# A change to a kernel

A Trainium2 kernel in raw Bass. Each change is traced through the code before it is run; then its result is given, and at the end why.

## The inputs

From the reference program:

~~~python
kernel_name = 'mk_dlrm_tower_d1_rec_r8_baf3f6'
~~~

The reference program's inputs, by name, type and shape:

~~~text
dense_ctx: float32 [512, 16]
ids: int32 [512, 39]
tbl_0: float32 [125000, 16]
tbl_1: float32 [1250, 16]
tbl_2: float32 [125000, 16]
tbl_3: float32 [125000, 16]
tbl_4: float32 [1000, 16]
tbl_5: float32 [1000, 16]
tbl_6: float32 [1000, 16]
tbl_7: float32 [12500, 16]
tbl_8: float32 [125000, 16]
tbl_9: float32 [125000, 16]
tbl_10: float32 [125000, 16]
tbl_11: float32 [1000, 16]
tbl_12: float32 [1250, 16]
tbl_13: float32 [12500, 16]
tbl_14: float32 [125000, 16]
tbl_15: float32 [125000, 16]
tbl_16: float32 [1000, 16]
tbl_17: float32 [1250, 16]
tbl_18: float32 [12500, 16]
tbl_19: float32 [1250, 16]
tbl_20: float32 [1250, 16]
tbl_21: float32 [1250, 16]
tbl_22: float32 [12500, 16]
tbl_23: float32 [125000, 16]
tbl_24: float32 [12500, 16]
tbl_25: float32 [12500, 16]
tbl_26: float32 [1000, 16]
tbl_27: float32 [1250, 16]
tbl_28: float32 [1000, 16]
tbl_29: float32 [12500, 16]
tbl_30: float32 [1000, 16]
tbl_31: float32 [1000, 16]
tbl_32: float32 [125000, 16]
tbl_33: float32 [125000, 16]
tbl_34: float32 [1000, 16]
tbl_35: float32 [1250, 16]
tbl_36: float32 [125000, 16]
tbl_37: float32 [12500, 16]
tbl_38: float32 [12500, 16]
W_top1: float32 [272, 512]
b_top1: float32 [512]
W_top2: float32 [512, 256]
b_top2: float32 [256]
W_top3: float32 [256, 1]
L0_rec_W0: float32 [128, 1521]
L0_rec_W1: float32 [128, 4992]
~~~

## The kernel

This version passes the check below. Parts that the changes do not touch are left out, as marked.

~~~python
from contextlib import ExitStack
import numpy as np
import concourse.bass as bass
from concourse import mybir
F32 = mybir.dt.float32
F32R = mybir.dt.float32r
I32 = mybir.dt.int32
ALU = mybir.AluOpType
ACT = mybir.ActivationFunctionType
P = 128
B, F, D, H = 512, 39, 16, 128
M1, M2, DENSE = 512, 256, 16
TILES = B // P
CB = 512 // D
COLS = P // CB
ALL = TILES * COLS
NG, GB = 4, 8
GF = F + 1
CHUNKS = 6
LEFT = F * (F + 1) // 2 - CHUNKS * P
STEPS = 4
SLOTS = COLS * STEPS
END = ALL * STEPS
SIZES = [125000, 1250, 125000, 125000, 1000, 1000, 1000, 12500, 125000, 125000, 125000, 1000, 1250, 12500,
         125000, 125000, 1000, 1250, 12500, 1250, 1250, 1250, 12500, 125000, 12500, 12500, 1000, 1250, 1000,
         12500, 1000, 1000, 125000, 125000, 1000, 1250, 125000, 12500, 12500]
ROWS_A, SPAN_A = 1000, 8
KEYS_A = ROWS_A // SPAN_A
NS = 8
NL = F - NS
WIDE = [NL + 1] + [NL] * (TILES - 1)
FIELDS_A = [f for f in range(F) if SIZES[f] == ROWS_A][0:NS]
ORDER = [f for f in range(F) if f not in FIELDS_A] + FIELDS_A
WA = SPAN_A * D
LOOKUPS = sum(WIDE)
PER_COL = WIDE[0] // COLS
LAST = STEPS - 1
E = B - P
LROWS = 96
LO = 64
ROWS = LO + F
SEL_ROWS = 112
BUFS = 3
DIRECT = BUFS
PER = P // WIDE[0]
MARKS = 2 + SPAN_A + 1
PIECES = [(t, f) for t in range(TILES) for f in range(WIDE[t] - NL, NS)]
G_START = [14, 14, 14, 12]
G_SPREAD = [(0, 2), (2, 3), (3, 5), (5, 6), (6, 8), (8, 10), (10, 11), (11, 13), (13, 14), (14, 16)]
G_DENSE = [(i, i + 2) for i in range(0, 16, 2)]
G_STEPS = [G_SPREAD, G_SPREAD, G_DENSE, G_DENSE[0:4]]
Z_STEPS = 5
LATE_COLS = 6
def base_fields():
    extra = list(range(LEFT, LEFT + P - 3 * F))
    return [p % 32 for p in range(96)] + [32 + (p % 7) for p in range(21)] + extra
def pair_tables():
    base = base_fields()
    want = [CHUNKS * base.count(v) + (v < LEFT) for v in range(F)]
    out = [{v} | {(v + s) % F for s in range(1, F // 2 + 1)} for v in range(F)]
    while True:
        over = [v for v in range(F) if len(out[v]) > want[v]]
        if not over:
            break
        came, queue = {over[0]: None}, [over[0]]
# ... lines 66 to 76 left out
    left = {v: sorted(out[v] - {v})[0] for v in range(LEFT)}
    rest = {v: sorted(out[v] - ({left[v]} if v in left else set())) for v in range(F)}
    partner = [[rest[base[p]].pop(0) for p in range(P)] for _ in range(CHUNKS)]
    return partner, left
def base_step(k):
    return STEPS * (k - 1) + (1 if k <= LATE_COLS else 0)
def split_step(k):
    return base_step(k) - (1 if k <= LATE_COLS else 2)
BASE_AT = {base_step(k): k for k in range(1, ALL)}
SPLIT_X_AT = {split_step(k): k for k in range(1, ALL)}
TURN_AT = {STEPS * (k + 1) + (1 if k + 2 <= LATE_COLS else 0): k for k in range(ALL)}
def t_uses():
    uses = [("base", 0)]
    for n in range(END + 1):
        if n in BASE_AT:
            uses.append(("base", BASE_AT[n]))
        if n in TURN_AT:
            uses.append(("xT", TURN_AT[n]))
    return uses
T_USES = t_uses()
def t_count(use):
    return T_USES.index(use) + 1
def lookups_of(k):
    t, c = divmod(k, COLS)
    first = sum(WIDE[0:t])
    return first + c * PER_COL, first + min((c + 1) * PER_COL, WIDE[t])
def rows_at(t):
    return sum(WIDE[0:t]) * P * D
SPLITS = {10: (0, 0, P), 26: (1, 0, P), 42: (2, 0, P), 54: (3, 0, P // 2), 58: (3, P // 2, P)}
HOT_AT = {2: 2, 6: 3}
def splits_done(t, p):
    return list(SPLITS.values()).index((t, p, P if t < TILES - 1 or p > 0 else P // 2)) + 1
def grams(n):
    for t in range(TILES):
        i = n - t * SLOTS - G_START[t]
        if 0 <= i < len(G_STEPS[t]):
            return [t * SLOTS + g for g in range(*G_STEPS[t][i])]
    return []
def layer2_at(n):
    for t in range(TILES - 1):
        i = n - t * SLOTS - G_START[t] - len(G_STEPS[t])
        if 0 <= i < Z_STEPS:
            return t, i * F // Z_STEPS, (i + 1) * F // Z_STEPS
    return None
def z_tile(n):
    for t in range(TILES - 1):
        if n == t * SLOTS + G_START[t] + len(G_STEPS[t]) + Z_STEPS:
            return t
    return None
def build(nc, small_ids, ids, keys, tables_a, marks, dense3, sel, ident, w0a, w0b, w1, wt1, wt1d3, wt2, wt3, b1,
          b2, tables, out):
    ctx = ExitStack()
    with ctx:
        def sb(name, shape, dt=F32):
            return ctx.enter_context(nc.sbuf_tensor(name, shape, dt))
        def ps(name, shape):
            return ctx.enter_context(nc.psum_tensor(name, shape, F32))
        def sem(name):
            return ctx.enter_context(nc.semaphore(name))
        rows_dram = nc.dram_tensor("rows_dram", (LOOKUPS, P, D), F32, kind="Internal")
        small_dram = nc.dram_tensor("small_dram", (B, NS, D), F32, kind="Internal")
        e_dram = nc.dram_tensor("e_dram", (B, D, 2 * GF), F32, kind="Internal")
        ids_sb = sb("ids_sb", [P, 2 * LOOKUPS], I32)
        index_sb = sb("index_sb", [P, LOOKUPS], I32)
        rows_sb = sb("rows_sb", [P, LOOKUPS, D])
        rows_hi = sb("rows_hi", [P, PER_COL, D], F32R)
        rows_lo = sb("rows_lo", [P, PER_COL, D], F32R)
        x_f = sb("x_f", [F, BUFS, 512])
        embT = sb("embT", [ROWS, 2, 512], F32R)
        emb_rows = sb("emb_rows", [P, WIDE[0] * D])
        emb_small = sb("emb_small", [P, TILES, NS * D])
        emb_split = sb("emb_split", [P, D, 2 * GF])
        sel_r = sb("sel_r", [SEL_ROWS, (CHUNKS + 2) * P], F32R)
# ... lines 150 to 157 left out
        x1_sb = sb("x1_sb", [P, 2, 512])
        x1T_hi = sb("x1T_hi", [P, COLS, NG, H], F32R)
        x1T_lo = sb("x1T_lo", [P, COLS, NG, H], F32R)
        e_diag = [sb(f"e_diag{i}", [P, GB, NG, 2 * GF], F32R) for i in range(COLS)]
        gram_sb = sb("gram_sb", [P, GF, P])
        z1T = sb("z1T", [P, B])
# ... lines 164 to 170 left out
        b2_sb = sb("b2_sb", [P, M2 // P])
        marks_sb = sb("marks_sb", [P, MARKS + NS])
        small_ids_sb = sb("small_ids_sb", [P, len(PIECES)], I32)
        place = sb("place", [P, len(PIECES)], I32)
# ... lines 175 to 183 left out
        prod_lo_flat = prod_lo[:, :, :, :].rearrange("p s a n -> p (s a n)")
        hot = [prod_lo_flat[0:KEYS_A, 0:NS * P], prod_lo_flat[0:KEYS_A, NS * P:2 * NS * P],
               x1T_hi_flat[0:KEYS_A, 2 * 512:], x1T_hi_flat[0:KEYS_A, 2 * 512:]]
        apart = x1T_lo_flat[0:KEYS_A, 2 * 512:]
        w0a_sb = prod[:, 0, :, :].rearrange("p a n -> p (a n)")[:, 0:(CHUNKS + 1) * H]
        w0b_sb = prod[:, 1, :, :].rearrange("p a n -> p (a n)")[:, 0:(CHUNKS + 1) * H]
# ... lines 190 to 194 left out
        def four_of_e(x):
            return x.rearrange("p s a n -> p (s a n)")[:, 0:4 * E].rearrange("p (k n) -> p k n", n=E)
# ... lines 197 to 205 left out
        sel_ps = [ps(f"sel_ps{i}", [P, 2, 512]) for i in range(2)]
        xt_pair = ps("xt_ps", [P, 2, 512])
        x1_ps, t_ps = xt_pair[:, 0, :], xt_pair[:, 1, :]
        gz_pair = ps("gz_ps", [P, 2, 512])
        gz_ps = [gz_pair[:, i, :] for i in range(2)]
        z_ps = gz_ps[1]
        h1_ps = [sel_ps[m // 2][:, m % 2, 0:E] for m in range(M1 // P)]
        h2_ps = [x1_ps[:, 0:E], sel_ps[0][:, 0, 0:E]]
        y_ps = sel_ps[0][0:1, 1, :]
        h1_late_ps, h2_late_ps = sel_ps[1][:, 0, :], sel_ps[1][:, 1, 0:M2]
        ids_in = sem("ids_in")
        index_ready = sem("index_ready")
        consts_in = sem("consts_in")
        dense_in = sem("dense_in")
        w1_in = sem("w1_in")
        tower_in = sem("tower_in")
        keys_in = sem("keys_in")
        small_a_in = sem("small_a_in")
        looked_up = [sem(f"looked_up{k}") for k in range(ALL)]
        small_stored = [sem(f"small_stored{t}") for t in range(TILES)]
        rows_stored = [sem(f"rows_stored{k}") for k in range(ALL)]
        x_in = [sem(f"x_in{i}") for i in range(BUFS)]
        x_small_in = [sem(f"x_small_in{i}") for i in range(BUFS)]
        rows_hi_done = sem("rows_hi_done")
        rows_lo_done = sem("rows_lo_done")
        x_hi_done = sem("x_hi_done")
        x_lo_done = sem("x_lo_done")
        emb_in = sem("emb_in")
        pick_ready = sem("pick_ready")
        keys_ready = sem("keys_ready")
        spread_done = sem("spread_done")
        hot_first_done = sem("hot_first_done")
        hot_done = sem("hot_done")
        apart_done = sem("apart_done")
        found_done = sem("found_done")
        picked_done = sem("picked_done")
        small_done = sem("small_done")
        sel_ready = sem("sel_ready")
        w0_sum = sem("w0_sum")
        w0_hi_done = sem("w0_hi_done")
        w0_ready = sem("w0_ready")
        diag_zero = sem("diag_zero")
        emb_hi_done = sem("emb_hi_done")
# ... lines 249 to 258 left out
        x1_taken = sem("x1_taken")
        diag_in = [sem(f"diag_in{i}") for i in range(COLS)]
        g_done = sem("g_done")
        g_taken = sem("g_taken")
# ... lines 263 to 282 left out
        block = ctx.enter_context(nc.Block())
        @block.sync
        def _(sp):
            def store_small(t):
                first = WIDE[t] - NL
                sp.wait_ge(small_done, t + 1)
                sp.dma_start(small_dram[t * P:(t + 1) * P, first:, :],
                             emb_small[:, t, first * D:].rearrange("p (f d) -> p f d", d=D)).then_inc(small_stored[t], 16)
            def store_rows(k):
                first, end = lookups_of(k)
                sp.wait_ge(looked_up[k], 16 * (end - first))
                sp.dma_start(rows_dram[first:end, :, :].rearrange("l p d -> p l d"), rows_sb[:, first:end, :]
                             ).then_inc(rows_stored[k], 16)
            def load_small(k):
                t, cols = k // COLS, slice(k * CB, (k + 1) * CB)
                if k >= BUFS:
                    sp.wait_ge(x_lo_done, k - BUFS + 1)
                sp.wait_ge(small_stored[t], 16)
                sp.dma_start(x_f[WIDE[t]:F, k % BUFS, :].rearrange("f (s d) -> f s d", d=D),
                             small_dram[cols, WIDE[t] - NL:, :].rearrange("s f d -> f s d")
                             ).then_inc(x_small_in[k % BUFS], 16)
            def load_x(k):
                t, c = divmod(k, COLS)
                n = WIDE[t]
                sp.wait_ge(rows_stored[k], 16)
                for f0, f1 in ((0, 16), (16, n)):
                    rows = bass.AP(rows_dram, rows_at(t) + (c * CB * n + f0) * D, [[D, f1 - f0], [n * D, CB], [1, D]])
                    sp.dma_start(x_f[f0:f1, k % BUFS, :].rearrange("f (s d) -> f s d", d=D), rows
                                 ).then_inc(x_in[k % BUFS], 16)
            def load_emb(t, p0, p1):
                n = WIDE[t]
                for k in range(t * COLS + p0 // CB, t * COLS + p1 // CB):
                    sp.wait_ge(rows_stored[k], 16)
                if t > 0:
                    sp.wait_ge(emb_lo_done, 2 * t)
                rows = bass.AP(rows_dram, rows_at(t) + p0 * n * D, [[n * D, p1 - p0], [1, n * D]])
                sp.dma_start(emb_rows[p0:p1, 0:n * D], rows).then_inc(emb_in, 16)
            def store_emb(t, p0, p1):
                sp.wait_ge(emb_lo_done, 2 * splits_done(t, p0))
                sp.dma_start(e_dram[t * P + p0:t * P + p1, :, :], emb_split[p0:p1, :, :]).then_inc(emb_stored, 16)
            def diagonals(t, c):
                sp.wait_ge(emb_stored, 16 * splits_done(t, c * CB // (P // 2) * (P // 2) if t == TILES - 1 else 0))
                if t == 0:
                    sp.wait_ge(diag_zero, c + 1)
                else:
                    sp.wait_ge(g_done, (t - 1) * SLOTS + NG * (c + 1))
                for k in range(GB):
                    rows = e_dram[t * P + c * CB:t * P + (c + 1) * CB, :, :].rearrange("(g k) d f -> k d g f", k=GB)
                    sp.dma_start(e_diag[c][k * D:(k + 1) * D, k, :, :].bitcast(F32), rows[k, :, :, :]
                                 ).then_inc(diag_in[c], 16)
            def bring(k):
                store_rows(k)
                load_small(k)
                load_x(k)
            def load_w1(i):
                sp.dma_start(w1_sb[:, i * 13:(i + 1) * 13, :], w1[:, i * 13:(i + 1) * 13, :]).then_inc(w1_in, 16)
            sp.dma_start(ids_sb[:, :], ids).then_inc(ids_in, 16)
            sp.dma_start(keys_sb, keys).then_inc(keys_in, 16)
            sp.dma_start(marks_sb[:, :], marks).then_inc(keys_in, 16)
            sp.dma_start(small_a, tables_a).then_inc(small_a_in, 16)
            sp.dma_start(small_ids_sb[:, :], small_ids).then_inc(keys_in, 16)
            sp.dma_start(w0a_sb, w0a).then_inc(consts_in, 16)
            sp.dma_start(w0b_sb, w0b).then_inc(consts_in, 16)
            sp.dma_start(sel_sb, sel).then_inc(consts_in, 16)
            sp.dma_start(ident_sb[:, :], ident).then_inc(consts_in, 16)
            store_small(0)
            load_small(0)
            store_small(1)
            store_rows(0)
            load_small(1)
            sp.dma_start(dense3_sb, dense3).then_inc(dense_in, 16)
            sp.dma_start(wt1d3_sb, wt1d3).then_inc(dense_in, 16)
            load_small(2)
            load_w1(0)
            store_rows(1)
# ... lines 358 to 368 left out
            store_small(3)
            for t in range(TILES - 1):
                k = COLS * (t + 1)
                if t > 0:
                    bring(k)
# ... lines 374 to 378 left out
                bring(k + 1)
                if t == TILES - 2:
                    load_emb(t + 1, 0, P // 2)
                diagonals(t, 2)
                diagonals(t, 3)
                bring(k + 2)
                bring(k + 3)
                if t == TILES - 2:
                    store_emb(t + 1, 0, P // 2)
                    diagonals(t + 1, 0)
                load_emb(t + 1, P // 2 if t == TILES - 2 else 0, P)
            diagonals(TILES - 1, 1)
            store_emb(TILES - 1, P // 2, P)
            diagonals(TILES - 1, 2)
            diagonals(TILES - 1, 3)
            sp.wait_ge(y_done, 1)
            sp.dma_start(out, y_sb).then_inc(y_out, 16)
            sp.wait_ge(y_out, 16)
        @block.gpsimd
        def _(pool):
            pool.wait_ge(index_ready, 1)
            for k in range(ALL):
                for i in range(*lookups_of(k)):
                    pool.indirect_dma_start(
                        rows_sb[:, i, :], None, tables,
                        bass.IndirectOffsetOnAxis(ap=index_sb[:, i:i + 1], axis=0),
                    ).then_inc(looked_up[k], 16)
        @block.tensor
        def _(pe):
            def selector(c):
                return sel_r[0:ROWS, c * P:(c + 1) * P]
            def t_turn(use):
                if use != T_USES[0]:
                    pe.wait_ge(t_free, t_count(use) - 1)
            def base_rows(k):
                t_turn(("base", k))
                if k == 0:
                    pe.wait_ge(sel_ready, 1)
                pe.wait_ge(x_lo_done, k + 1)
                nc.tensor.matmul(t_ps, selector(0), embT[:, k % 2, :], start=True, stop=True).then_inc(t_full, 1)
            def transpose_x1(k):
                t_turn(("xT", k))
                pe.wait_ge(x1_taken, k + 1)
                for g in range(NG):
                    mm = nc.tensor.transpose(t_ps[:, g * P:(g + 1) * P], x1_sb[:, k % 2, g * P:(g + 1) * P],
                                             ident_sb[:, :])
                mm.then_inc(t_full, 1)
            def partners(n):
                k, s = divmod(n, STEPS)
                if n >= 2:
                    pe.wait_ge(mult_done, n - 1)
                if s < LAST:
                    for a in range(2):
                        mm = nc.tensor.matmul(sel_ps[s % 2][:, a, :], selector(1 + 2 * s + a), embT[:, k % 2, :],
                                              start=True, stop=True)
                else:
                    mm = nc.tensor.matmul(sel_ps[s % 2][0:LROWS, 0, :], selector(1 + CHUNKS)[:, 0:LROWS],
                                          embT[:, k % 2, :], start=True, stop=True)
                mm.then_inc(sel_done, 1)
            def main(n):
                k, s = divmod(n, STEPS)
                if n == 0:
                    pe.wait_ge(w0_ready, 1)
# ... lines 442 to 469 left out
            def layer2(t, j0, j1):
                if j0 == 0:
                    pe.wait_ge(g_taken, (t + 1) * SLOTS)
                    if t == 0:
                        pe.wait_ge(w1_in, 3 * 16)
                for j in range(j0, j1):
                    mm = nc.tensor.matmul(z_ps[:, 0:P], w1_sb[:, j, :], gram_sb[:, j, :],
                                          start=(j == 0), stop=(j == F - 1))
                if j1 == F:
                    mm.then_inc(z_done, 1)
# ... lines 480 to 493 left out
            def tower2(m):
                if m == 0:
                    pe.wait_ge(wt_ready, 2)
                    pe.wait_ge(x1_taken, ALL)
                cols = slice(m * P, (m + 1) * P)
                for k in range(M1 // P):
                    pe.wait_ge(h1_lo_done, k + 1)
                    nc.tensor.matmul(h2_ps[m], wt2_hi[:, k, cols], h1_hi[:, k, :], start=(k == 0), stop=False)
                    nc.tensor.matmul(h2_ps[m], wt2_hi[:, k, cols], h1_lo[:, k, :], start=False, stop=False)
                    mm = nc.tensor.matmul(h2_ps[m], wt2_lo[:, k, cols], h1_hi[:, k, :], start=False,
                                          stop=(k == M1 // P - 1))
                mm.then_inc(h2_ps_done, 1)
            def eighth(pair, f):
                return pair[:, f // 4, f % 4 * P:(f % 4 + 1) * P]
            def spread(t, pair):
                if t == 0:
                    pe.wait_ge(pick_ready, 1)
                    pe.wait_ge(keys_ready, 3)
                elif t > 1:
                    pe.wait_ge(picked_done, t if t == 3 else 1)
                for f in range(WIDE[t] - NL, NS):
                    row = pick_r[:, f:f + 1].to_broadcast([NS, KEYS_A])
                    mm = nc.tensor.matmul(eighth(pair, f)[0:KEYS_A, :], row, keys_r[:, t * P:(t + 1) * P],
                                          start=True, stop=True)
                mm.then_inc(spread_done, 1)
            def find(t, pair):
                if t == 0:
                    pe.wait_ge(hot_first_done, 1)
                    pe.wait_ge(small_a_in, 16)
                else:
                    pe.wait_ge(hot_done, t)
                for f in range(WIDE[t] - NL, NS):
                    mm = nc.tensor.matmul(eighth(pair, f), hot[t][:, f * P:(f + 1) * P].bitcast(F32),
                                          small_a[0:KEYS_A, f * WA:(f + 1) * WA], start=True, stop=True)
                mm.then_inc(found_done, 1)
            def keep_busy(times, n):
                for _ in range(times):
                    nc.tensor.matmul(sel_ps[1][:, 0, 0:n], small_a[0:KEYS_A, 0:P], small_a[0:KEYS_A, 0:n],
                                     start=True, stop=True)
            spread(0, sel_ps[0])
# ... lines 534 to 541 left out
            for n in range(END):
                k, s = divmod(n, STEPS)
                if n in BASE_AT:
                    base_rows(BASE_AT[n])
# ... lines 546 to 565 left out
            for i in range(60, 64):
                gram(i)
                if i % 2 == 1:
                    tower1(i // 2 - 28)
            layer2(TILES - 1, 0, F)
            pe.wait_ge(tower_in, 5 * 16)
            tower2(0)
            pe.wait_ge(z_taken, 2 * TILES)
            for m in range(M1 // P):
                o = h1_late_ps[:, m * P:(m + 1) * P]
# ... lines 576 to 582 left out
                for k in range(M1 // P):
                    pe.wait_ge(h1_late_done, k + 1)
                    mm = nc.tensor.matmul(h2_late_ps[:, m * P:(m + 1) * P], wt2_sb[:, k, m * P:(m + 1) * P],
                                          h1_late[:, k, :], start=(k == 0), stop=(k == M1 // P - 1))
            mm.then_inc(h2_late_ps_done, 1)
            for k in range(M2 // P):
                pe.wait_ge(h2_done, k + 1)
                nc.tensor.matmul(y_ps[:, 0:E], wt3_sb[:, k:k + 1], h2[:, k, :],
                                 start=(k == 0), stop=(k == M2 // P - 1))
            for k in range(M2 // P):
                pe.wait_ge(h2_late_done, k + 1)
                mm = nc.tensor.matmul(y_ps[:, E:B], wt3_sb[:, k:k + 1], h2_late[:, k, :],
                                      start=(k == 0), stop=(k == M2 // P - 1))
            mm.then_inc(y_ps_done, 1)
        @block.scalar
        def _(act):
            def copy(o, i):
                return nc.scalar.activation(o, i, ACT.Copy)
            def split_x(k):
                if k >= 2:
                    act.wait_ge(sel_done, STEPS * (k - 1))
                if k < DIRECT:
                    act.wait_ge(looked_up[k], 16 * PER_COL)
                    if k > 0:
                        act.wait_ge(rows_lo_done, k)
                    copy(rows_hi[:, :, :], rows_sb[:, k * PER_COL:(k + 1) * PER_COL, :]).then_inc(rows_hi_done, 1)
                    act.wait_ge(rows_hi_done, k + 1)
                    to = embT[0:WIDE[0], k % 2, :].rearrange("f (l j d) -> f l j d", j=PER, d=D)
                    for j in range(PER):
                        copy(to[:, :, j, :], rows_hi[j * WIDE[0]:(j + 1) * WIDE[0], :, :].bitcast(F32))
                    act.wait_ge(x_small_in[k % BUFS], 16 * (k // BUFS + 1))
                    copy(embT[WIDE[0]:F, k % 2, :], x_f[WIDE[0]:F, k % BUFS, :]).then_inc(x_hi_done, 1)
                else:
                    act.wait_ge(x_small_in[k % BUFS], 16 * (k // BUFS + 1))
                    act.wait_ge(x_in[k % BUFS], 2 * 16 * (k // BUFS))
                    copy(embT[0:F, k % 2, :], x_f[:, k % BUFS, :]).then_inc(x_hi_done, 1)
            def split_emb(t, p0, p1):
                n, rows = WIDE[t], slice(p0, p1)
                act.wait_ge(emb_in, 16 * splits_done(t, p0))
                if t > 0:
                    act.wait_ge(emb_stored, 16 * t)
                copy(emb_split[rows, :, 0:n].bitcast(F32R), emb_rows[rows, 0:n * D].rearrange("p (f d) -> p d f", d=D)
                     ).then_inc(emb_hi_done, 1)
                act.wait_ge(small_done, t + 1)
                copy(emb_split[rows, :, n:F].bitcast(F32R),
                     emb_small[rows, t, (n - NL) * D:].rearrange("p (f d) -> p d f", d=D)).then_inc(emb_hi_done, 1)
            def take_base(k):
                act.wait_ge(t_full, t_count(("base", k)))
                if k >= 2:
                    act.wait_ge(mult_done, STEPS * (k - 1))
                copy(base_sb[:, k % 2, :], t_ps).then_inc(t_free, 1)
            def take_x1T(k):
                act.wait_ge(t_full, t_count(("xT", k)))
                copy(x1T_hi[:, k % COLS, :, :].rearrange("p n h -> p (n h)"), t_ps).then_inc(xT_hi_done, 1)
            def products_hi(n):
                s = n % STEPS
                act.wait_ge(mult_done, n + 1)
                if n >= STEPS:
                    act.wait_ge(main_done, n - STEPS + 1)
                if s < LAST:
                    copy(prod_hi[:, s, :, :], prod[:, s, :, :]).then_inc(hi_done, 1)
                else:
                    copy(prod_hi[0:LROWS, s, 0, :], prod[0:LROWS, s, 0, :]).then_inc(hi_done, 1)
            def take_x1(k):
                act.wait_ge(main_done, STEPS * (k + 1))
                copy(x1_sb[:, k % 2, :], x1_ps).then_inc(x1_taken, 1)
            def take_gram(i):
                act.wait_ge(g_done, i + 1)
                if i % SLOTS == 0 and i > 0:
                    act.wait_ge(z_taken, 2 * (i // SLOTS))
                b0 = i % SLOTS * GB
                copy(gram_sb[:, :, b0:b0 + GB].rearrange("p j b -> p b j"),
                     gz_ps[i % 2][:, 0:GB * GF].rearrange("p (b j) -> p b j", b=GB)).then_inc(g_taken, 1)
            def dense_high():
                act.wait_ge(dense_in, 2 * 16)
                copy(dense3_r[:, :], dense3_sb)
                copy(wt1d3_r[:, :], wt1d3_sb).then_inc(dense_hi_done, 1)
            def relu(o, i, bias):
                return nc.scalar.activation(o, i, ACT.Relu, bias=bias)
            def z_high():
                act.wait_ge(z_taken, 2 * (TILES - 1))
                copy(z_hi[:, 0, :], z1T[:, 0:E])
                copy(z_hi[:, 1, :], z2T[:, 0:E]).then_inc(z_hi_done, 1)
            def weights_high(i):
                if i == 0:
                    act.wait_ge(tower_in, 5 * 16)
                act.wait_ge(main_done, END - 3 + i)
                copy([wt1_hi, wt2_hi][i], [wt1_sb, wt2_sb][i][:, :, :]).then_inc(wt_hi_done, 1)
            def take_h1(m):
                if m == 0:
                    act.wait_ge(main_done, END)
                    act.wait_ge(lo_done, END)
                act.wait_ge(h1_ps_done, m + 1)
                relu(h1[:, m, :], h1_ps[m], b1_sb[:, m:m + 1])
                relu(h1_hi[:, m, :], h1_ps[m], b1_sb[:, m:m + 1]).then_inc(h1_hi_done, 1)
            def zero_diag(i):
                nc.scalar.activation(e_diag[i][:, :, :, :].rearrange("p b g f -> p (b g f)"),
                                     marks_sb[:, 2:3].to_broadcast([P, NG * GB * 2 * GF]), ACT.Copy,
                                     scale=0.0).then_inc(diag_zero, 1)
            def hot_act(t, pair):
                act.wait_ge(spread_done, t + 1)
                if t > 1:
                    act.wait_ge(found_done, t)
                found = pair[0:KEYS_A, :, :].rearrange("k a n -> k (a n)")
                nc.scalar.activation(apart, found, ACT.Abs, bias=marks_sb[0:KEYS_A, 0:1]).then_inc(apart_done, 1)
                act.wait_ge(apart_done, t)
                nc.scalar.activation(hot[t], apart.bitcast(F32), ACT.Relu, scale=-1.0,
                                     bias=marks_sb[0:KEYS_A, MARKS - 1:MARKS]).then_inc(hot_done, 1)
            act.wait_ge(keys_in, 3 * 16)
            copy(pick_r, marks_sb[0:NS, MARKS:]).then_inc(pick_ready, 1)
            nc.scalar.activation(embT[32:LO, :, :], marks_sb[32:LO, 2:3].unsqueeze(2).to_broadcast([LO - 32, 2, 512]),
                                 ACT.Copy, scale=0.0)
            hot_act(1, sel_ps[1])
            act.wait_ge(consts_in, 4 * 16)
            copy(sel_r[:, :], sel_sb).then_inc(sel_ready, 1)
            act.wait_ge(w0_sum, 1)
            copy(w0_hi[:, :, :].rearrange("p k h -> p (k h)"), w0a_sb).then_inc(w0_hi_done, 1)
            split_x(0)
            take_base(0)
            products_hi(0)
            for n in range(END):
                k, s = divmod(n, STEPS)
                if n + 1 < END:
                    products_hi(n + 1)
                if n in SPLIT_X_AT:
                    split_x(SPLIT_X_AT[n])
                if n > 0:
                    for i in grams(n - 1):
# ... lines 711 to 737 left out
            take_h1(2)
            take_h1(3)
            weights_high(1)
            def take_h2(m):
                act.wait_ge(h2_ps_done, m + 1)
                relu(h2[:, m, :], h2_ps[m], b2_sb[:, m:m + 1]).then_inc(h2_done, 1)
            take_h2(0)
            act.wait_ge(h1_late_ps_done, 1)
            for m in range(M1 // P):
                relu(h1_late[:, m, :], h1_late_ps[:, m * P:(m + 1) * P], b1_sb[:, m:m + 1]).then_inc(h1_late_done, 1)
            take_h2(1)
            act.wait_ge(h2_late_ps_done, 1)
            for m in range(M2 // P):
                relu(h2_late[:, m, :], h2_late_ps[:, m * P:(m + 1) * P], b2_sb[:, m:m + 1]).then_inc(h2_late_done, 1)
            act.wait_ge(y_ps_done, 1)
            copy(y_sb, y_ps).then_inc(y_done, 1)
        @block.vector
        def _(dve):
            def subtract(o, whole, hi):
                return nc.vector.tensor_tensor(o, whole, hi, ALU.subtract)
            def split_x(k):
                if k < DIRECT:
                    dve.wait_ge(rows_hi_done, k + 1)
                    subtract(rows_lo[:, :, :], rows_sb[:, k * PER_COL:(k + 1) * PER_COL, :], rows_hi[:, :, :].bitcast(F32)
                             ).then_inc(rows_lo_done, 1)
                    dve.wait_ge(rows_lo_done, k + 1)
                    to = embT[LO:LO + WIDE[0], k % 2, :].rearrange("f (l j d) -> f l j d", j=PER, d=D)
                    for j in range(PER):
                        nc.vector.tensor_copy(to[:, :, j, :], rows_lo[j * WIDE[0]:(j + 1) * WIDE[0], :, :].bitcast(F32))
                    dve.wait_ge(x_hi_done, k + 1)
                    subtract(embT[LO + WIDE[0]:ROWS, k % 2, :], x_f[WIDE[0]:F, k % BUFS, :], embT[WIDE[0]:F, k % 2, :].bitcast(F32)
                             ).then_inc(x_lo_done, 1)
                else:
                    dve.wait_ge(x_hi_done, k + 1)
                    subtract(embT[LO:ROWS, k % 2, :], x_f[:, k % BUFS, :], embT[0:F, k % 2, :].bitcast(F32)
                             ).then_inc(x_lo_done, 1)
            def split_emb(t, p0, p1):
                n, rows, done = WIDE[t], slice(p0, p1), 2 * splits_done(t, p0)
                dve.wait_ge(emb_hi_done, done - 1)
                subtract(emb_split[rows, :, GF:GF + n], emb_rows[rows, 0:n * D].rearrange("p (f d) -> p d f", d=D),
                         emb_split[rows, :, 0:n]).then_inc(emb_lo_done, 1)
                dve.wait_ge(emb_hi_done, done)
                subtract(emb_split[rows, :, GF + n:GF + F],
                         emb_small[rows, t, (n - NL) * D:].rearrange("p (f d) -> p d f", d=D),
                         emb_split[rows, :, n:F]).then_inc(emb_lo_done, 1)
            def multiply(n):
                k, s = divmod(n, STEPS)
                dve.wait_ge(sel_done, n + 1)
                if s == 0:
                    dve.wait_ge(t_free, t_count(("base", k)))
                if n >= STEPS:
                    dve.wait_ge(hi_done, n - STEPS + 1)
                if s < LAST:
                    base = base_sb[:, k % 2, :].unsqueeze(1).to_broadcast([P, 2, 512])
                    nc.vector.tensor_tensor(prod[:, s, :, :], sel_ps[s % 2][:, :, :], base,
                                            ALU.mult).then_inc(mult_done, 1)
                else:
                    nc.vector.tensor_tensor(prod[0:LROWS, s, 0, :], sel_ps[s % 2][0:LROWS, 0, :],
                                            base_sb[0:LROWS, k % 2, :], ALU.mult).then_inc(mult_done, 1)
            def products_lo(n):
                s = n % STEPS
                dve.wait_ge(hi_done, n + 1)
                if n >= STEPS:
                    dve.wait_ge(main_done, n - STEPS + 1)
                if s < LAST:
                    subtract(prod_lo[:, s, :, :], prod[:, s, :, :],
                             prod_hi[:, s, :, :].bitcast(F32)).then_inc(lo_done, 1)
                else:
                    subtract(prod_hi[32:64, s, 0, :], prod[32:64, s, 0, :],
                             prod_hi[32:64, s, 0, :].bitcast(F32)).then_inc(lo_done, 1)
            def take_x1T(k):
                dve.wait_ge(xT_hi_done, k + 1)
                subtract(x1T_lo[:, k % COLS, :, :].rearrange("p n h -> p (n h)"), t_ps,
                         x1T_hi[:, k % COLS, :, :].rearrange("p n h -> p (n h)").bitcast(F32)).then_inc(t_free, 1)
            def take_z(t):
                dve.wait_ge(g_taken, (t + 1) * SLOTS)
                done = slice(t * P, (t + 1) * P)
                nc.vector.tensor_copy(z1T[:, done], gram_sb[:, F, :]).then_inc(z_taken, 1)
                dve.wait_ge(z_done, t + 1)
                nc.vector.tensor_copy(z2T[:, done], z_ps[:, 0:P]).then_inc(z_taken, 1)
            def dense_low():
                dve.wait_ge(dense_hi_done, 1)
                subtract(dense3_r[32:64, :], dense3_sb[32:64, :], dense3_r[32:64, :].bitcast(F32))
                subtract(wt1d3_r[64:96, :], wt1d3_sb[64:96, :],
                         wt1d3_r[64:96, :].bitcast(F32)).then_inc(dense_ready, 1)
            def z_low():
                dve.wait_ge(z_hi_done, 1)
                subtract(z_lo[:, 0, :], z1T[:, 0:E], z_hi[:, 0, :].bitcast(F32))
                subtract(z_lo[:, 1, :], z2T[:, 0:E], z_hi[:, 1, :].bitcast(F32)).then_inc(z_ready, 1)
            def weights_low(i):
                dve.wait_ge(wt_hi_done, i + 1)
                subtract([wt1_lo, wt2_lo][i], [wt1_sb, wt2_sb][i][:, :, :],
                         [wt1_hi, wt2_hi][i].bitcast(F32)).then_inc(wt_ready, 1)
            def h1_low(m):
                dve.wait_ge(h1_hi_done, m + 1)
                subtract(h1_lo[:, m, :], h1[:, m, :], h1_hi[:, m, :].bitcast(F32)).then_inc(h1_lo_done, 1)
            def index():
                dve.wait_ge(ids_in, 16)
                nc.vector.tensor_tensor(index_sb[:, :], ids_sb[:, 0:LOOKUPS], ids_sb[:, LOOKUPS:],
                                        ALU.add).then_inc(index_ready, 1)
            def keys_and_masks():
                dve.wait_ge(keys_in, 3 * 16)
                nc.vector.tensor_scalar(keys_sb, keys_sb, -SPAN_A, None, ALU.bitwise_and).then_inc(keys_ready, 1)
                nc.vector.tensor_scalar(place[:, :], small_ids_sb[:, :], SPAN_A - 1, None, ALU.bitwise_and
                                        ).then_inc(keys_ready, 1)
                dve.wait_ge(keys_ready, 2)
                nc.vector.tensor_copy(keys_r, keys_sb).then_inc(keys_ready, 1)
                a = place[:, :].unsqueeze(2).to_broadcast([P, len(PIECES), SPAN_A])
                b = marks_sb[:, 2:2 + SPAN_A].unsqueeze(1).to_broadcast([P, len(PIECES), SPAN_A])
                nc.vector.tensor_tensor(mask_sb, a, b, ALU.is_equal).then_inc(keys_ready, 1)
            def hot_first(pair):
                first = (WIDE[0] - NL) * P
                dve.wait_ge(spread_done, 1)
                nc.vector.tensor_scalar(hot[0][:, first:], pair[0:KEYS_A, :, :].rearrange("k a n -> k (a n)")[:, first:],
                                        marks_sb[0:KEYS_A, 1:2], None, ALU.is_equal).then_inc(hot_first_done, 1)
            def pick(t, pair):
                dve.wait_ge(found_done, t + 1)
                dve.wait_ge(keys_ready, 4)
                if t > 0:
                    dve.wait_ge(small_done, t)
                first, end = WIDE[t] - NL, NS
                m, n = PIECES.index((t, first)), end - first
                found = pair[:, :, :].rearrange("p a n -> p (a n)")[:, first * WA:]
                keep = picked[:, 0:n * WA]
                masks = mask_sb[:, m:m + n, :].unsqueeze(2).to_broadcast([P, n, D, SPAN_A])
                nc.vector.tensor_tensor(keep.rearrange("p (f d a) -> p f d a", d=D, a=SPAN_A),
                                        found.rearrange("p (f d a) -> p f d a", d=D, a=SPAN_A), masks, ALU.mult
                                        ).then_inc(picked_done, 1)
                dve.wait_ge(picked_done, t + 1)
                nc.vector.tensor_reduce(emb_small[:, t, first * D:], keep.rearrange("p (f a) -> p f a", a=SPAN_A),
                                        mybir.AxisListType.X, ALU.add).then_inc(small_done, 1)
            index()
            keys_and_masks()
            hot_first(sel_ps[0])
            pick(0, gz_pair)
            dve.wait_ge(consts_in, 4 * 16)
            nc.vector.tensor_tensor(w0a_sb, w0a_sb, w0b_sb, ALU.add).then_inc(w0_sum, 1)
            pick(1, sel_ps[0])
            split_x(0)
            dve.wait_ge(w0_hi_done, 1)
            n = CHUNKS * H
            subtract(w0_lo[:, :, :].rearrange("p k h -> p (k h)"), w0a_sb[:, 0:n],
                     w0_hi[:, 0:CHUNKS, :].rearrange("p k h -> p (k h)").bitcast(F32))
            subtract(w0_hi[64:96, CHUNKS, :], w0a_sb[64:96, n:n + H],
                     w0_hi[64:96, CHUNKS, :].bitcast(F32)).then_inc(w0_ready, 1)
            dve.wait_ge(w0_ready, 1)
            multiply(0)
            multiply(1)
# ... lines 886 to 916 left out
def kernel(**inputs):
# ... lines 918 to 922 left out
    rows = np.arange(P)
# ... lines 924 to 945 left out
    first = np.cumsum([0] + [SIZES[f] for f in ORDER[0:WIDE[0] - 1]]).astype(ids.dtype)
    at, plus, small_ids = [], [], []
    for t, n in enumerate(WIDE):
        rows = ids[t * P:(t + 1) * P]
        at.append(rows[:, 0:n].reshape(n, P).T)
        plus.append(np.tile(first[0:n], (P, 1)).reshape(n, P).T)
# ... lines 952 to 981 left out
    aps = {n: nc.dram_tensor(f"{n}_dram", a.shape, mybir.dt.from_np(a.dtype), kind="ExternalInput").ap()
           for n, a in arrays.items()}
    out = nc.dram_tensor("y_dram", (1, B), F32, kind="ExternalOutput").ap()
# ... lines 985 to 988 left out
~~~

## The check

Each version is built for the chip and then run in the instruction-level simulator with its race detector on. The run must end, and the outputs must be finite and agree with the reference within bounds. A version can fail by a data race, a semaphore race, a deadlock, NaN or inf, wrong values, a read of memory that it has not written, or a refusal by the build. The simulator fills memory that was never written with NaN and refuses most reads of bytes that still belong to an earlier tile.

## Change 1, to the kernel above

~~~diff
--- before.py
+++ after.py
@@ -28,7 +28,7 @@
 KEYS_A = ROWS_A // SPAN_A
 NS = 8
 NL = F - NS
-WIDE = [NL + 1] + [NL] * (TILES - 1)
+WIDE = [NL + 1] * TILES
 FIELDS_A = [f for f in range(F) if SIZES[f] == ROWS_A][0:NS]
 ORDER = [f for f in range(F) if f not in FIELDS_A] + FIELDS_A
 WA = SPAN_A * D
@@ -41,7 +41,6 @@
 ROWS = LO + F
 SEL_ROWS = 112
 BUFS = 3
-DIRECT = BUFS
 PER = P // WIDE[0]
 MARKS = 2 + SPAN_A + 1
 PIECES = [(t, f) for t in range(TILES) for f in range(WIDE[t] - NL, NS)]
@@ -224,7 +223,6 @@
         looked_up = [sem(f"looked_up{k}") for k in range(ALL)]
         small_stored = [sem(f"small_stored{t}") for t in range(TILES)]
         rows_stored = [sem(f"rows_stored{k}") for k in range(ALL)]
-        x_in = [sem(f"x_in{i}") for i in range(BUFS)]
         x_small_in = [sem(f"x_small_in{i}") for i in range(BUFS)]
         rows_hi_done = sem("rows_hi_done")
         rows_lo_done = sem("rows_lo_done")
@@ -301,14 +299,6 @@
                 sp.dma_start(x_f[WIDE[t]:F, k % BUFS, :].rearrange("f (s d) -> f s d", d=D),
                              small_dram[cols, WIDE[t] - NL:, :].rearrange("s f d -> f s d")
                              ).then_inc(x_small_in[k % BUFS], 16)
-            def load_x(k):
-                t, c = divmod(k, COLS)
-                n = WIDE[t]
-                sp.wait_ge(rows_stored[k], 16)
-                for f0, f1 in ((0, 16), (16, n)):
-                    rows = bass.AP(rows_dram, rows_at(t) + (c * CB * n + f0) * D, [[D, f1 - f0], [n * D, CB], [1, D]])
-                    sp.dma_start(x_f[f0:f1, k % BUFS, :].rearrange("f (s d) -> f s d", d=D), rows
-                                 ).then_inc(x_in[k % BUFS], 16)
             def load_emb(t, p0, p1):
                 n = WIDE[t]
                 for k in range(t * COLS + p0 // CB, t * COLS + p1 // CB):
@@ -333,7 +323,6 @@
             def bring(k):
                 store_rows(k)
                 load_small(k)
-                load_x(k)
             def load_w1(i):
                 sp.dma_start(w1_sb[:, i * 13:(i + 1) * 13, :], w1[:, i * 13:(i + 1) * 13, :]).then_inc(w1_in, 16)
             sp.dma_start(ids_sb[:, :], ids).then_inc(ids_in, 16)
@@ -601,21 +590,16 @@
             def split_x(k):
                 if k >= 2:
                     act.wait_ge(sel_done, STEPS * (k - 1))
-                if k < DIRECT:
-                    act.wait_ge(looked_up[k], 16 * PER_COL)
-                    if k > 0:
-                        act.wait_ge(rows_lo_done, k)
-                    copy(rows_hi[:, :, :], rows_sb[:, k * PER_COL:(k + 1) * PER_COL, :]).then_inc(rows_hi_done, 1)
-                    act.wait_ge(rows_hi_done, k + 1)
-                    to = embT[0:WIDE[0], k % 2, :].rearrange("f (l j d) -> f l j d", j=PER, d=D)
-                    for j in range(PER):
-                        copy(to[:, :, j, :], rows_hi[j * WIDE[0]:(j + 1) * WIDE[0], :, :].bitcast(F32))
-                    act.wait_ge(x_small_in[k % BUFS], 16 * (k // BUFS + 1))
-                    copy(embT[WIDE[0]:F, k % 2, :], x_f[WIDE[0]:F, k % BUFS, :]).then_inc(x_hi_done, 1)
-                else:
-                    act.wait_ge(x_small_in[k % BUFS], 16 * (k // BUFS + 1))
-                    act.wait_ge(x_in[k % BUFS], 2 * 16 * (k // BUFS))
-                    copy(embT[0:F, k % 2, :], x_f[:, k % BUFS, :]).then_inc(x_hi_done, 1)
+                act.wait_ge(looked_up[k], 16 * PER_COL)
+                if k > 0:
+                    act.wait_ge(rows_lo_done, k)
+                copy(rows_hi[:, :, :], rows_sb[:, k * PER_COL:(k + 1) * PER_COL, :]).then_inc(rows_hi_done, 1)
+                act.wait_ge(rows_hi_done, k + 1)
+                to = embT[0:WIDE[0], k % 2, :].rearrange("f (l j d) -> f l j d", j=PER, d=D)
+                for j in range(PER):
+                    copy(to[:, :, j, :], rows_hi[j * WIDE[0]:(j + 1) * WIDE[0], :, :].bitcast(F32))
+                act.wait_ge(x_small_in[k % BUFS], 16 * (k // BUFS + 1))
+                copy(embT[WIDE[0]:F, k % 2, :], x_f[WIDE[0]:F, k % BUFS, :]).then_inc(x_hi_done, 1)
             def split_emb(t, p0, p1):
                 n, rows = WIDE[t], slice(p0, p1)
                 act.wait_ge(emb_in, 16 * splits_done(t, p0))
@@ -683,10 +667,12 @@
                 act.wait_ge(spread_done, t + 1)
                 if t > 1:
                     act.wait_ge(found_done, t)
+                first = (WIDE[t] - NL) * P
                 found = pair[0:KEYS_A, :, :].rearrange("k a n -> k (a n)")
-                nc.scalar.activation(apart, found, ACT.Abs, bias=marks_sb[0:KEYS_A, 0:1]).then_inc(apart_done, 1)
+                nc.scalar.activation(apart[:, first:], found[:, first:], ACT.Abs, bias=marks_sb[0:KEYS_A, 0:1]
+                                     ).then_inc(apart_done, 1)
                 act.wait_ge(apart_done, t)
-                nc.scalar.activation(hot[t], apart.bitcast(F32), ACT.Relu, scale=-1.0,
+                nc.scalar.activation(hot[t][:, first:], apart[:, first:].bitcast(F32), ACT.Relu, scale=-1.0,
                                      bias=marks_sb[0:KEYS_A, MARKS - 1:MARKS]).then_inc(hot_done, 1)
             act.wait_ge(keys_in, 3 * 16)
             copy(pick_r, marks_sb[0:NS, MARKS:]).then_inc(pick_ready, 1)
@@ -756,21 +742,16 @@
             def subtract(o, whole, hi):
                 return nc.vector.tensor_tensor(o, whole, hi, ALU.subtract)
             def split_x(k):
-                if k < DIRECT:
-                    dve.wait_ge(rows_hi_done, k + 1)
-                    subtract(rows_lo[:, :, :], rows_sb[:, k * PER_COL:(k + 1) * PER_COL, :], rows_hi[:, :, :].bitcast(F32)
-                             ).then_inc(rows_lo_done, 1)
-                    dve.wait_ge(rows_lo_done, k + 1)
-                    to = embT[LO:LO + WIDE[0], k % 2, :].rearrange("f (l j d) -> f l j d", j=PER, d=D)
-                    for j in range(PER):
-                        nc.vector.tensor_copy(to[:, :, j, :], rows_lo[j * WIDE[0]:(j + 1) * WIDE[0], :, :].bitcast(F32))
-                    dve.wait_ge(x_hi_done, k + 1)
-                    subtract(embT[LO + WIDE[0]:ROWS, k % 2, :], x_f[WIDE[0]:F, k % BUFS, :], embT[WIDE[0]:F, k % 2, :].bitcast(F32)
-                             ).then_inc(x_lo_done, 1)
-                else:
-                    dve.wait_ge(x_hi_done, k + 1)
-                    subtract(embT[LO:ROWS, k % 2, :], x_f[:, k % BUFS, :], embT[0:F, k % 2, :].bitcast(F32)
-                             ).then_inc(x_lo_done, 1)
+                dve.wait_ge(rows_hi_done, k + 1)
+                subtract(rows_lo[:, :, :], rows_sb[:, k * PER_COL:(k + 1) * PER_COL, :], rows_hi[:, :, :].bitcast(F32)
+                         ).then_inc(rows_lo_done, 1)
+                dve.wait_ge(rows_lo_done, k + 1)
+                to = embT[LO:LO + WIDE[0], k % 2, :].rearrange("f (l j d) -> f l j d", j=PER, d=D)
+                for j in range(PER):
+                    nc.vector.tensor_copy(to[:, :, j, :], rows_lo[j * WIDE[0]:(j + 1) * WIDE[0], :, :].bitcast(F32))
+                dve.wait_ge(x_hi_done, k + 1)
+                subtract(embT[LO + WIDE[0]:ROWS, k % 2, :], x_f[WIDE[0]:F, k % BUFS, :], embT[WIDE[0]:F, k % 2, :].bitcast(F32)
+                         ).then_inc(x_lo_done, 1)
             def split_emb(t, p0, p1):
                 n, rows, done = WIDE[t], slice(p0, p1), 2 * splits_done(t, p0)
                 dve.wait_ge(emb_hi_done, done - 1)
~~~

### Trace

1. The hunks in order.
 - `WIDE = [NL + 1] * TILES`: 32 lookups per tile instead of 32, 31, 31, 31. It moves LOOKUPS, PIECES, `rows_sb`, `rows_dram`, the ids and index tiles, and every `WIDE[t]` slice.
 - `DIRECT` goes.
 - The `x_in` semaphores go.
 - `load_x` goes, with its wait on `rows_stored[k]` and its DMAs into `x_f[0:n]`.
 - `bring` loses `load_x(k)`.
 - ACT `split_x` takes the direct branch for every k: `rows_sb`, `rows_hi`, `embT`, `looked_up`, `rows_lo_done`, `rows_hi_done`.
 - `hot_act` works from column `first`: `pair` in PSUM, `apart`, `hot[t]`.
 - DVE `split_x` takes the direct branch for every k: `rows_lo`, `embT`, `x_f`.

2. Constants. F=39, NS=8, NL=31, CB=32, COLS=4, ALL=16, PER=128//32=4, PER_COL=32//4=8. LOOKUPS goes from 125 to 128. `lookups_of(k)` gives 32t+8c to 32t+8c+8, which is 8k to 8k+8. For k=3 that is 24..32, for k=7 56..64, for k=15 120..128. ACT and DVE read `rows_sb[:, k * PER_COL:(k + 1) * PER_COL, :]`, the same range. With the old widths k=4 would match but k=8 would start at 63, not 64. The uniform width removes that mismatch.

3. Does `looked_up[k]` reach 16*PER_COL = 128 for every k? Pool issues one indirect DMA per lookup, each adding 16, so 8 give 128. The old k=7 had 7 lookups (112) and would have hung here; now it has 8. Only the full count of all eight DMAs is waited for, and each k has its own semaphore, so no partial count can meet the wait.

4. Data layout. The host line `rows[:, 0:n].reshape(n, P).T` places flat element l*128+p at partition p, lookup l. With n=32, p=32j+f gives sample 4l+j and field f. The copies read `rows_hi[j * WIDE[0]:(j + 1) * WIDE[0], :, :]` into `to[:, :, j, :]`, column (4l+j)*D+d. For k=5 (t=1, c=1), l runs 8..15 in the tile, hence samples 32..63, matching `cols` = 160..191 in `load_small`. `plus` uses `first[0:n]`, whose 32 entries cover ORDER[31], so the offset of the extra field exists for all tiles.

5. `rows_hi` has one buffer for 16 uses. ACT overwrites it for k after `act.wait_ge(rows_lo_done, k)`, met by the DVE subtract of k-1, the only DVE reader. ACT's own four copies of k-1 precede it on the strict FIFO, and the wait on `x_lo_done`-gated PE work lies between: ACT's `sel_done >= 4*(k-1)` does not cover k-1 itself. What does cover the copies of k-1? At k<=6, `products_hi(4(k-1)+1)` precedes `split_x(k)`; it needs `mult_done`, from partners of k-1, which follow `base_rows(k-1)` with `x_lo_done >= k`, which follows `x_hi_done >= k`. For k>6, split_step is 4k-6, after PE's base at 4k-8 as `T_USES` and the loop put it, and step 4k-5 has been multiplied. The visible FIFO order and these semaphores close the reuse.

6. `rows_lo` is overwritten by DVE for k after its own copies of k-1. Those precede the `x_lo_done` increment of k-1 on the same FIFO, which PE met before the multiplications just named. The new read after write, subtract then `tensor_copy`, has `dve.wait_ge(rows_lo_done, k + 1)`.

7. `embT[:, k % 2, :]`. ACT waits `sel_done >= 4(k-1)`, all partners of k-2, before `rows_hi`; for k=3 that is 8, for k=15 56. DVE now writes `embT[64:96]` before `x_hi_done` of k. Is that write early? It waits `rows_hi_done >= k+1`, incremented after ACT's `sel_done` wait, so PE has finished with the buffer. PE then waits `x_lo_done >= k+1`, last in DVE's sequence and after `x_hi_done`. Rows 0..31, 32..38, 64..95 and 96..102 are all written; rows 39..63 stay zero from the initial activation.

8. Partition legality. ACT starts are 0, 32, 64, 96 into 0, and 32 into 32. The DVE subtract reads `x_f[32:39]` and `embT[32:39]`, one quadrant, and writes from 96. `rows_sb` and `rows_hi` both start at 0. The two-input quadrant hang that the Trainium skill's VectorE page describes needs inputs in different quadrants, absent here.

9. `x_f`. Rows 32..38 are loaded by `load_small(k)`; rows 0..31 have no printed reader left. The reload waits `x_lo_done >= k-2`, after both readers of k-3. `x_small_in[k % 3]` is waited at 16*(k//3+1): 32 for k=3, 96 for k=15. Loads of one slot never overlap, because the consumer of the older one must finish first.

10. Waits removed with `load_x`. `rows_stored[k]` is still awaited in `load_emb` for all four columns of a tile before DRAM is read. With n=32 it reads 512 elements per sample into `emb_rows`, sized WIDE[0]*D=512. `split_emb` uses n:F = 32:39 and `emb_small[..., D:]`, which `pick` writes from `first * D` = 16. A call to `load_x` in the omitted SP lines cannot be seen; the omitted regions are untouched by the diff.

11. Deadlock? ACT's new wait on DVE is on `rows_lo_done >= k`. By step 5 DVE has completed `split_x(k-1)` once the products before ACT's `split_x(k)` are ready. For k=1, split_step is 0 and `products_hi(1)` already follows `split_x(0)`. Pool's gathers wait only for `index_ready`. SP has fewer waits than before. No cycle appears.

12. Hot path. PIECES is now 28, seven per tile. `spread(t)` and `find(t)` run f=1..7, so eighth 0 of `pair` may be unwritten. Does anything read it? `hot_act` reads `found[:, first:]` with first=128, writes `apart[:, 128:]` and `hot[t][:, 128:]`, and `find` reads `hot[t]` from f=1. `pick` reads from `first * WA` = 128 and uses `PIECES.index((t, 1))`. `store_small` writes `small_dram` fields 1..7 and `load_small` reads the same. All agree. Seven eighths cross a bank boundary in one ACT read, as `hot_first` does on DVE, and `spread_done` orders it after the matmuls.

13. Space. `rows_sb` grows by 3*16*4=192 bytes, `ids_sb` by 24, `index_sb` by 12; `small_ids_sb` and `place` shrink by 12 each. The total cannot be formed from the printed lines, and the growth is small. The names `rows_sb`, `rows_hi` and `rows_lo` live longer as read buffers; no printed view reuses them, though the alias lines are partly left out.

14. Weighing. No fault is met in the printed lines. The riskiest new access is the overwrite of the single `rows_hi` for k>=3, closed against the DVE read by `act.wait_ge(rows_lo_done, k)`; next is the range read from `rows_sb`, closed by the uniform WIDE. The remaining risk is an unseen alias or call. The forecast is that the version passes.

Verdict before the run: it passes the check (chance of passing: 85 in 100).

### Result

The version passed the check. It also gave the right result on a Trainium2 chip.

## Why change 1 passed

A near version read memory that it had not written, or went out of bounds:

~~~text
RuntimeError: Attempt to read data for psum tensor sel_ps1 (id: 2) accessed memory that's partially uninitialized
~~~

From that version to this one:

~~~diff
--- before.py
+++ after.py
@@ -668,8 +668,10 @@
                 if t > 1:
                     act.wait_ge(found_done, t)
+                first = (WIDE[t] - NL) * P
                 found = pair[0:KEYS_A, :, :].rearrange("k a n -> k (a n)")
-                nc.scalar.activation(apart, found, ACT.Abs, bias=marks_sb[0:KEYS_A, 0:1]).then_inc(apart_done, 1)
+                nc.scalar.activation(apart[:, first:], found[:, first:], ACT.Abs, bias=marks_sb[0:KEYS_A, 0:1]
+                                     ).then_inc(apart_done, 1)
                 act.wait_ge(apart_done, t)
-                nc.scalar.activation(hot[t], apart.bitcast(F32), ACT.Relu, scale=-1.0,
+                nc.scalar.activation(hot[t][:, first:], apart[:, first:].bitcast(F32), ACT.Relu, scale=-1.0,
                                      bias=marks_sb[0:KEYS_A, MARKS - 1:MARKS]).then_inc(hot_done, 1)
             act.wait_ge(keys_in, 3 * 16)
~~~

The easiest place to break is `hot_act`. With `WIDE = [NL + 1] * TILES`, `spread(1, pair)` loops `range(WIDE[t] - NL, NS)`, so f is 1 to 7 and the first 128 columns of `sel_ps[1]` stay unwritten. In the old kernel WIDE[1] was 31, f started at 0, and all eight pieces were written; that protected the whole-pair read.

The near version kept `activation(apart, found, ACT.Abs, ...)` over the whole pair. Its run stopped on `sel_ps1` as "partially uninitialized". The message names no instruction, but the two versions differ only in `hot_act`, whose one PSUM read is `found`, and the printed call on that tensor is `hot_act(1, sel_ps[1])`. Here `first = (WIDE[t] - NL) * P` gives 128, and `found[:, first:]`, `apart[:, first:]` and `hot[t][:, first:]` skip the gap. `find` reads `hot[t]` from f = 1, so the skipped columns are not needed.

The rule, that PSUM may be read only where it was written, comes from the check and the message.

The uniform width also makes the slice `k * PER_COL` in `split_x` equal `lookups_of(k)`, with eight gathers and a count of 128 for every k. `act.wait_ge(rows_lo_done, k)` holds the single `rows_hi` until the DVE subtract has read it.

The trace in hindsight. Step 12 decided it: it asked who reads eighth 0 and closed on `found[:, first:]`, the line whose absence broke the near version. Step 14 ranked `rows_hi` as the riskiest access.

Step 5 is false for k = 7: "after PE's base at 4k-8". That gives 20, but `base_step(6)` is 4*5 + 1 = 21. For k above 6, product 4k-5 belongs to k-2, so for k above 7 it proves the copies of k-1 finished through the order of `base_rows` and `partners` in the PE loop, which is partly left out. Steps 6 and 11 lean on the same point. For k up to 6 the chain holds, since 4k-3 belongs to k-1. Step 10's "all four columns of a tile" is too wide for the last tile: `load_emb(t + 1, 0, P // 2)` waits for `rows_stored` of columns 0 and 1 only, which hold the rows that it reads.

The pass settles the simulator's view of left-out calls and aliases; the chip run shows right values.

To carry over. When a width change makes producers start at a later piece, check that every whole-tile read of that PSUM pair starts at the same piece, including reads whose extra columns are never used afterwards.
